# A change to a kernel

A Trainium2 kernel in raw Bass. Each change is traced through the code before it is run; then its result is given, and at the end why.

## The inputs

The reference program's inputs, by name, type and shape:

~~~text
x: float32 [32, 32, 512]
itok_B_0_23: int32 [32]
itok_B_0_2: int32 [32]
L0_cond_W: float32 [512, 512]
L0_cond_b: float32 [512]
L0_cond_lora_As: float32 [32, 512, 16]
L0_cond_lora_Bs: float32 [32, 16, 512]
L0_attn_Wq: float32 [512, 512]
L0_attn_Wk: float32 [512, 128]
L0_attn_Wv: float32 [512, 128]
L0_attn_Wo: float32 [512, 512]
L0_attn_cos: float32 [512, 16]
L0_attn_sin: float32 [512, 16]
L0_cond2_W: float32 [512, 512]
L0_cond2_lora_A: float32 [5, 512, 32]
L0_cond2_lora_B_w: float32 [512, 32]
L0_ffn_router_w: float32 [4, 512]
L0_ffn_A: float32 [4, 16, 512]
L0_ffn_B: float32 [4, 512, 16]
~~~

## The kernel

This version passes the check below. Parts that the changes do not touch are left out, as marked.

~~~python
from contextlib import ExitStack
import numpy as np
import concourse.bass as bass
from concourse import mybir
F32 = mybir.dt.float32
F32R = mybir.dt.float32r
I32 = mybir.dt.int32
ALU = mybir.AluOpType
ACT = mybir.ActivationFunctionType
AX = mybir.AxisListType
P = 128
B, T, D = 32, 32, 512
KT = D // P
G = 4
SEQ = B // G
TOK = SEQ * T
TT = TOK // P
HD, NG, PH = 16, 8, 4
R1, R2 = 16, 32
SLOTS, LABELS = 32, 5
E, R = 4, 16
EW = E * R + E
PAIRS = SEQ // 2
NEG = -3.0e38
STEPS = 9
POOL_SLOTS, ACT_SLOTS = 3, 2
C_ID, C_SEL, C_CAUSAL, C_KG, C_SLOT, C_LABEL, C_TRI, C_SIGN, C_N = 0, 128, 384, 416, 420, 428, 432, 464, 465
M_CS, M_BIAS, M_SMALL = 0, 2 * T, 2 * T + KT
M_N = M_SMALL + C_N - C_CAUSAL
W_RAT, W_BW, W_A2T, W_BT, W_N = 0, KT * EW, KT * EW + KT * P, KT * EW + KT * P + 2 * D, KT * EW + KT * P + 3 * D
def rope_rows():
    p = np.arange(P)
    return HD * (NG // 2 * (p // 64) + p % 32 // 8) + 8 * (p // 32 % 2) + p % 8
# ... lines 34 to 49 left out
def program(nc, xt, xn, idt, wt, wq, wkv, wo, w2, mix_in, small_in, lA, lB, consts, out):
    ctx = ExitStack()
    with ctx:
        def sb(name, shape, dt=F32):
            return ctx.enter_context(nc.sbuf_tensor(name, shape, dt))
        def sem(name):
            return ctx.enter_context(nc.semaphore(name))
        K = sb("K", [P, C_CAUSAL])
# ... lines 58 to 61 left out
        WT = [sb(f"WT{i}", [P, KT, D], F32R) for i in "hl"]
        Wqn = sb("Wqn", [P, KT, D])
        Wq = [sb(f"Wq{i}", [P, KT, PH, P], F32R) for i in "hl"]
        Wkv = [sb(f"Wkv{i}", [P, KT, 2, P], F32R) for i in "hl"]
        Won = Wqn
        Wo = [sb(f"Wo{i}", [P, PH, D], F32R) for i in "hl"]
        BT = [sb("BTh", [P, D], F32R),
              sb("BTl", [P, D], F32R)]
        RL = sb("RL", [P, LABELS, KT, EW])
        RS = sb("RS", [P, SEQ, KT, EW])
# ... lines 72 to 93 left out
        PT = sb("PT", [P, 2, 4, P])
        RTT = PT[0:EW].rearrange("p i s n -> p (i s n)")[:, 0:D]
# ... lines 96 to 99 left out
        RAT = early[:, W_RAT:W_BW].rearrange("p (c n) -> p c n", c=KT)
# ... lines 101 to 103 left out
        x1T = sb("x1T", [P, TT, KT, P])
        Wkvn = x1T[:].rearrange("p t (k n) m -> p (t k) n m", n=2)
        still = sb("still", [P, P])
        mid = sb("mid", [P, TT, EW])
# ... lines 108 to 117 left out
        bank = [ctx.enter_context(nc.psum_tensor(f"bank{i}", [P, 512], F32)) for i in range(8)]
        FR, SMALL, SC, YB, ZB, XB = bank[0:2], bank[2], bank[3:5], bank[5], bank[6], bank[7]
        d_ids, d_K, d_mix, d_kv, d_o, d_w2, d_small, d_bt, d_xres, d_rs, d_slot_pool, d_slot_act = map(
            sem, "d_ids d_K d_mix d_kv d_o d_w2 d_small d_bt d_xres d_rs d_slot_pool d_slot_act".split())
        d_W = [sem(f"d_W{k}") for k in range(KT)]
        d_q = [sem(f"d_q{k}") for k in range(2)]
# ... lines 124 to 126 left out
        RTT_ps, RTT_sb, C4_ps, C4_sb, RL_ps, RL_sb, BT_h, zeroed, signed, blank = map(
            sem, "RTT_ps RTT_sb C4_ps C4_sb RL_ps RL_sb BT_h zeroed signed blank".split())
        WT_h, WT_l, Wq_h, Wq_l, Wkv_h, Wkv_l, Wo_h, Wo_l, BT_l, xT_h, xT_l, yT_h, yT_l, cT_l = map(
            sem, "WT_h WT_l Wq_h Wq_l Wkv_h Wkv_l Wo_h Wo_l BT_l xT_h xT_l yT_h yT_l cT_l".split())
        h_ps, h_sb, y_half, y_ps, q_ps, q_sb, kv_ps, kv_sb, kx_sb, k_sin, q_sin, k_cos, q_cos = map(
            sem, "h_ps h_sb y_half y_ps q_ps q_sb kv_ps kv_sb kx_sb k_sin q_sin k_cos q_cos".split())
# ... lines 133 to 140 left out
        COS, SIN = mix[:, M_CS:M_CS + T], mix[:, M_CS + T:M_CS + 2 * T]
        bias = mix[:, M_BIAS:M_BIAS + KT]
        def small(col, n):
            return mix[:, M_SMALL + col - C_CAUSAL:M_SMALL + col - C_CAUSAL + n]
        def flat(ap):
            return ap.rearrange("p a b -> p (a b)")
        def load_slots(eng, g, seqs, arrived):
            for s in seqs:
                slot = eng.value_load(ids[0:1, 0, g * SEQ + s:g * SEQ + s + 1], min_val=0, max_val=SLOTS - 1)
                eng.dma_start(A1[g % 2][:, s].rearrange("p r k -> p (r k)"),
                              lA[bass.ds(slot, 1)].rearrange("a p n -> p (a n)")).then_inc(arrived, 16)
                eng.dma_start(B1[g % 2][R1 * s:R1 * (s + 1), :],
                              lB[bass.ds(slot, 1)].rearrange("a r o -> (a r) o")).then_inc(arrived, 16)
        block = ctx.enter_context(nc.Block())
        @block.sync
        def _(sp):
            xf = xn.rearrange("(g t s) u d -> g t (s u) d", g=G, t=TT)
            of = out.rearrange("(g t s) u d -> g t (s u) d", g=G, t=TT)
            def load_x_half(g, h):
                sp.dma_start(xF[g % 2][:, 2 * h:2 * h + 2], xt[g, :, 2 * h:2 * h + 2]).then_inc(d_x[g % 2][h], 16)
            def load_x(g):
                if g >= 2:
                    sp.wait_ge(h_ps, g - 1)
                    sp.wait_ge(xT_l, 2 * (g - 1))
                for h in range(2):
                    load_x_half(g, h)
            def load_labels(g):
                if g:
                    sp.wait_ge(mid_ps, TT * g)
                else:
                    sp.wait_ge(RL_sb, KT)
                    sp.wait_ge(BT_l, 1)
                for s in range(SEQ):
                    label = sp.value_load(ids[0:1, 1, g * SEQ + s:g * SEQ + s + 1], min_val=0, max_val=LABELS - 1)
                    sp.dma_start(RS[:, s].rearrange("p k n -> p (k n)"),
                                 RL[:, bass.ds(label, 1)].rearrange("p a k n -> p (a k n)")).then_inc(d_rs, 16)
            def load_xres(g):
                if g:
                    sp.wait_ge(x1_sb, TT * g)
                for t in range(TT):
                    sp.dma_start(xres[:, t, :], xf[g, t]).then_inc(d_xres, 16)
            def next_slots(g):
                if g >= 2:
                    sp.wait_ge(h_ps, g - 1)
                    sp.wait_ge(y_ps, 2 * (g - 1))
                load_slots(sp, g, range(SEQ), d_slot[g % 2])
            def load_w(k):
                sp.dma_start(Wn[:, k], wt[k]).then_inc(d_W[k], 16)
            def load_ids():
                sp.dma_start(ids[:], idt).then_inc(d_ids, 16)
            def load_wq(i):
                sp.dma_start(Wqn[:, 2 * i:2 * i + 2], wq[:, 2 * i:2 * i + 2]).then_inc(d_q[i], 16)
            def load_constants():
                sp.dma_start(K[:], consts[:, 0:C_CAUSAL]).then_inc(d_K, 16)
            def load_mix():
                sp.dma_start(mix[:], mix_in).then_inc(d_mix, 16)
            def first_slots():
                sp.wait_ge(d_ids, 16)
                load_slots(sp, 0, range(POOL_SLOTS + ACT_SLOTS, SEQ), d_slot[0])
            def load_wkv():
                sp.dma_start(Wkvn, wkv).then_inc(d_kv, 16)
            def load_w2():
                sp.wait_ge(WT_l, KT)
                sp.dma_start(W2[:], w2).then_inc(d_w2, 16)
            def load_small():
                sp.dma_start(early[:, 0:W_BT], small_in[:, 0:W_BT]).then_inc(d_small, 16)
            def load_wo():
                sp.wait_ge(Wq_l, KT)
                sp.dma_start(Won[:], wo).then_inc(d_o, 16)
            def load_b():
                sp.dma_start(Btn, small_in[:, W_BT:W_N]).then_inc(d_bt, 16)
            def store_tile(g, t):
                sp.wait_ge(fin_sb, TT * g + t + 1)
                sp.dma_start(of[g, t], x1[:, g % 2, t, :]).then_inc(d_out[g % 2], 16)
            load_ids()
            load_x_half(0, 0)
            load_x_half(0, 1)
            load_w(3)
            load_mix()
            first_slots()
            load_wkv()
            load_x(1)
            load_small()
            load_w2()
            load_wo()
            load_x(2)
            load_b()
            load_constants()
            next_slots(1)
            load_x(3)
            next_slots(2)
            next_slots(3)
            load_xres(0)
            load_labels(0)
            load_labels(1)
            load_xres(1)
            store_tile(0, 0)
            load_xres(2)
            store_tile(0, 1)
            load_labels(2)
            store_tile(1, 0)
            load_xres(3)
            store_tile(1, 1)
            load_labels(3)
            store_tile(2, 0)
            store_tile(2, 1)
            store_tile(3, 0)
            store_tile(3, 1)
            for i in range(2):
                sp.wait_ge(d_out[i], 16 * TT * G // 2)
        @block.scalar
        def _(act):
            def load_w(k):
                act.dma_start(Wn[:, k], wt[k]).then_inc(d_W[k], 16)
            def load_wq(i):
                act.dma_start(Wqn[:, 2 * i:2 * i + 2], wq[:, 2 * i:2 * i + 2]).then_inc(d_q[i], 16)
            def first_slot(i):
                act.wait_ge(d_ids, 16)
                load_slots(act, 0, [POOL_SLOTS + i], d_slot_act)
            def copy(dst, src):
                return nc.scalar.copy(dst, src)
            def load_exp():
                act.wait_ge(zeroed, 1)
                nc.scalar.activation(gs[:], gr[:], ACT.Exp)
            def x_high(g, h):
                act.wait_ge(d_x[g % 2][h], 16 * (g // 2 + 1))
                if g:
                    act.wait_ge(y_ps, 2 * g)
                copy(flat(xT[0][:, 2 * h:2 * h + 2]), flat(xF[g % 2][:, 2 * h:2 * h + 2])).then_inc(xT_h, 1)
            def w_high(k):
                act.wait_ge(d_W[k], 16)
                copy(WT[0][:, k], Wn[:, k]).then_inc(WT_h, 1)
            def wq_high(c):
                act.wait_ge(d_q[c // 2], 16)
                copy(flat(Wq[0][:, c]), Wqn[:, c]).then_inc(Wq_h, 1)
            def wo_high(h):
                act.wait_ge(d_o, 16)
                copy(Wo[0][:, h], Won[:, h]).then_inc(Wo_h, 1)
            def y_high(g, h):
                if g == 0:
                    act.wait_ge(d_mix, 16)
                act.wait_ge(y_ps, 2 * g + h + 1)
                for c in (2 * h, 2 * h + 1):
                    nc.scalar.activation(yS[0][:, c, :], FR[h][:, (c % 2) * TOK:(c % 2 + 1) * TOK], ACT.Identity,
                                         bias=bias[:, c:c + 1]).then_inc(yT_h, 1)
            def swap(dst, src):
                for r in range(0, P, 32):
                    i = copy(dst[r:r + 32], src[r ^ 32:(r ^ 32) + 32])
                return i
            def q_swap(g, h):
                act.wait_ge(q_ps, 2 * g + h + 1)
                swap(flat(qx[:, 2 * h:2 * h + 2]), FR[h][:]).then_inc(q_sb, 1)
            def kv_copy(g):
                act.wait_ge(kv_ps, g + 1)
                copy(flat(kv[:]), SMALL[:]).then_inc(kv_sb, 1)
            def k_swap(g):
                swap(kx[:], SMALL[:, 0:TOK]).then_inc(kx_sb, 1)
            def v_copy(g):
                act.wait_ge(vs_ps, g + 1)
                copy(Vbd[:].rearrange("p s h n -> p (s h n)"), SMALL[:]).then_inc(vbd_sb, 1)
            def rtt_copy():
                act.wait_ge(RTT_ps, 1)
                copy(RTT, YB[0:EW]).then_inc(RTT_sb, 1)
            def b_high():
                act.wait_ge(d_bt, 16)
                nc.scalar.mul(BT[0][:], Btn, 4.0).then_inc(BT_h, 1)
            def rl_copy(k, src):
                act.wait_ge(RL_ps, k + 1)
                copy(RL[:, :, k], src[:, 0:LABELS * EW].rearrange("p (l n) -> p l n", l=LABELS)).then_inc(RL_sb, 1)
            def exp(g, j):
                act.wait_ge(shifted, PAIRS * g + j + 1)
                nc.scalar.activation(flat(ex[:, j]), flat(sm[:, j % 2]), ACT.Exp, scale=HD ** -0.5).then_inc(exped, 1)
            def pt_copy(g, j, src):
                act.wait_ge(pt_ps, PAIRS * g + j + 1)
                copy(flat(PT[:, j % 2]), src[:]).then_inc(pt_sb, 1)
            def ctx_high(g, r, src):
                act.wait_ge(ctx_ps, 2 * g + r + 1)
                copy(cT[0][:, :, 4 * r:4 * r + 4, :].rearrange("p h s t -> p s h t"),
                     src[:].rearrange("p (s h t) -> p s h t", s=4, h=PH)).then_inc(ctx_sb, 1)
            def x1_cols(g, t, src):
                act.wait_ge(x1T_ps, TT * g + t + 1)
                copy(flat(x1T[:, t]), src[:]).then_inc(x1T_sb, 1)
            def last_cols(half, src):
                act.wait_ge(x1T_ps, TT * G + half)
                copy(flat(x1T[:, 1, 2 * half:2 * half + 2]), src[:, 0:D // 2]).then_inc(x1T_sb, 1)
            def gate_exp(g, ts, n=0):
                act.wait_ge(g_step, STEPS * (g + n) + 4)
                nc.scalar.activation(flat(le[:, ts]), flat(lm[:, ts]), ACT.Exp).then_inc(g_exp, 1)
            def mgT_copy(g, ts, src):
                act.wait_ge(mgT_ps, TT * g + ts.stop)
                copy(mgT[:, ts], src[:, 2 * P:4 * P].rearrange("p (t n) -> p t n", t=TT)[:, ts]).then_inc(mgT_h, ts.stop - ts.start)
            load_w(0)
            load_w(1)
            load_w(2)
            load_exp()
            first_slot(0)
            x_high(0, 0)
            w_high(0)
            first_slot(1)
            w_high(1)
            x_high(0, 1)
            w_high(2)
            load_wq(0)
            w_high(3)
            load_wq(1)
            wq_high(0)
            wq_high(1)
            wq_high(2)
            wq_high(3)
            y_high(0, 0)
            y_high(0, 1)
            x_high(1, 0)
            rtt_copy()
            x_high(1, 1)
            q_swap(0, 0)
            q_swap(0, 1)
            kv_copy(0)
            b_high()
            k_swap(0)
            rl_copy(0, ZB)
            wo_high(0)
            wo_high(1)
            rl_copy(1, YB)
            v_copy(0)
            rl_copy(2, XB)
            exp(0, 0)
            wo_high(2)
            y_high(1, 0)
            y_high(1, 1)
            x_high(2, 0)
            x_high(2, 1)
            rl_copy(3, ZB)
            exp(0, 1)
            exp(0, 2)
            kv_copy(1)
            k_swap(1)
            wo_high(3)
            q_swap(1, 0)
            exp(0, 3)
            pt_copy(0, 0, ZB)
            pt_copy(0, 1, YB)
            q_swap(1, 1)
            pt_copy(0, 2, YB)
            ctx_high(0, 0, ZB)
            pt_copy(0, 3, XB)
            exp(1, 0)
            ctx_high(0, 1, ZB)
            v_copy(1)
            y_high(2, 0)
            exp(1, 1)
            y_high(2, 1)
            x_high(3, 0)
            x_high(3, 1)
            x1_cols(0, 0, XB)
            x1_cols(0, 1, YB)
            pt_copy(1, 0, ZB)
            exp(1, 2)
            pt_copy(1, 1, YB)
            gate_exp(0, slice(0, TT))
            q_swap(2, 0)
            kv_copy(2)
            mgT_copy(0, slice(0, TT), XB)
            k_swap(2)
            ctx_high(1, 0, ZB)
            exp(1, 3)
            q_swap(2, 1)
            pt_copy(1, 2, YB)
            pt_copy(1, 3, XB)
            ctx_high(1, 1, ZB)
            exp(2, 0)
            v_copy(2)
            exp(2, 1)
# ... lines 413 to 428 left out
            pt_copy(2, 3, XB)
            ctx_high(2, 1, ZB)
            exp(3, 0)
            v_copy(3)
            exp(3, 1)
            pt_copy(3, 0, FR[0])
            x1_cols(2, 0, XB)
            x1_cols(2, 1, YB)
            exp(3, 2)
            pt_copy(3, 1, FR[1])
            exp(3, 3)
            ctx_high(3, 0, ZB)
            pt_copy(3, 2, FR[0])
            gate_exp(2, slice(0, TT))
            pt_copy(3, 3, FR[1])
            ctx_high(3, 1, SMALL)
            x1_cols(3, 0, SC[0])
            mgT_copy(2, slice(0, TT), XB)
            gate_exp(3, slice(0, 1))
            last_cols(0, FR[0])
            last_cols(1, FR[1])
            gate_exp(3, slice(1, 2), 1)
            mgT_copy(3, slice(0, 1), SC[0])
            mgT_copy(3, slice(1, 2), SC[1])
        @block.gpsimd
        def _(pool):
            def norm(g, j):
                pool.wait_ge(recip, PAIRS * g + j + 1)
                nc.gpsimd.tensor_tensor(ex[:, j], ex[:, j],
                                        ri[:, j, :, None].broadcast_to((P, 2 * NG, T)), ALU.mult).then_inc(normed, 1)
            def shift(g, j):
                pool.wait_ge(maxed, PAIRS * g + j + 1)
                nc.gpsimd.tensor_tensor(sm[:, j % 2], sm[:, j % 2], mx[:, j, :, None].broadcast_to((P, 2 * NG, T)),
                                        ALU.subtract).then_inc(shifted, 1)
            def k_times_cos(g):
                if g == 0:
                    pool.wait_ge(d_mix, 16)
                pool.wait_ge(kv_sb, g + 1)
                nc.gpsimd.tensor_tensor(qkc[:, PH].rearrange("p (s t) -> p s t", t=T), kv[:, 0].rearrange("p (s t) -> p s t", t=T),
                                        COS[:, None, :].broadcast_to((P, SEQ, T)), ALU.mult).then_inc(k_cos, 1)
            def k_times_sin(g):
                if g == 0:
                    pool.wait_ge(signed, 1)
                pool.wait_ge(kx_sb, g + 1)
                nc.gpsimd.tensor_tensor(qks[:, PH].rearrange("p (s t) -> p s t", t=T), kx[:].rearrange("p (s t) -> p s t", t=T),
                                        sin2[:, None, :].broadcast_to((P, SEQ, T)), ALU.mult).then_inc(k_sin, 1)
            def k_sum(g):
                pool.wait_ge(k_sin, g + 1)
                pool.wait_ge(k_cos, g + 1)
                nc.gpsimd.tensor_tensor(kr[:], qkc[:, PH], qks[:, PH], ALU.add).then_inc(k_rope, 1)
            def q_sum(g, h):
                pool.wait_ge(q_sin, 2 * g + h + 1)
                pool.wait_ge(q_cos, 2 * g + h + 1)
                s = slice(2 * h, 2 * h + 2)
                nc.gpsimd.tensor_tensor(qr[:, :, s, :].rearrange("p s h t -> p h s t"),
                                        qkc[:, s].rearrange("p h (s t) -> p h s t", t=T),
                                        qks[:, s].rearrange("p h (s t) -> p h s t", t=T), ALU.add).then_inc(q_rope, 1)
            def k_blocks(g, r):
                pool.wait_ge(k_rope, g + 1)
                nc.gpsimd.tensor_tensor(Kbd[:, 4 * r:4 * r + 4],
                                        kr[:, 4 * T * r:4 * T * (r + 1)].rearrange("p (s t) -> p s t", t=T)[:, :, None].broadcast_to((P, 4, NG // 2, T)),
                                        small(C_KG, NG // 2)[:, None, :, None].broadcast_to((P, 4, NG // 2, T)), ALU.mult).then_inc(kbd_sb, 1)
            def wkv_high():
                pool.wait_ge(d_kv, 16)
                nc.gpsimd.tensor_copy(Wkv[0][:], Wkvn).then_inc(Wkv_h, 1)
            def wkv_low():
                pool.wait_ge(Wkv_h, 1)
                nc.gpsimd.tensor_tensor(Wkv[1][:], Wkvn, Wkv[0][:].bitcast(F32), ALU.subtract).then_inc(Wkv_l, 1)
            def wo_low(h):
                pool.wait_ge(Wo_h, h + 1)
                nc.gpsimd.tensor_tensor(Wo[1][:, h], Won[:, h], Wo[0][:, h].bitcast(F32), ALU.subtract).then_inc(Wo_l, 1)
            def first_slots():
                pool.wait_ge(d_ids, 16)
                load_slots(pool, 0, range(POOL_SLOTS), d_slot_pool)
            first_slots()
            wkv_high()
            wkv_low()
            q_sum(0, 0)
            k_times_sin(0)
            k_times_cos(0)
            k_sum(0)
            k_blocks(0, 0)
            q_sum(0, 1)
            wo_low(0)
            shift(0, 0)
            wo_low(1)
            wo_low(2)
            k_blocks(0, 1)
            shift(0, 1)
            shift(0, 2)
            norm(0, 0)
            norm(0, 1)
            k_times_cos(1)
            k_times_sin(1)
            norm(0, 2)
            shift(0, 3)
            k_sum(1)
            wo_low(3)
            k_blocks(1, 0)
            q_sum(1, 0)
            norm(0, 3)
            q_sum(1, 1)
            shift(1, 0)
            norm(1, 0)
            k_blocks(1, 1)
            shift(1, 1)
            shift(1, 2)
            norm(1, 1)
            shift(1, 3)
            norm(1, 2)
            q_sum(2, 0)
            norm(1, 3)
            k_times_cos(2)
            k_times_sin(2)
            k_sum(2)
            q_sum(2, 1)
            k_blocks(2, 0)
            shift(2, 0)
            k_blocks(2, 1)
            shift(2, 1)
            norm(2, 0)
            norm(2, 1)
            shift(2, 2)
            shift(2, 3)
            norm(2, 2)
            q_sum(3, 0)
            norm(2, 3)
            k_times_cos(3)
            q_sum(3, 1)
            k_times_sin(3)
            k_sum(3)
            k_blocks(3, 0)
            k_blocks(3, 1)
            shift(3, 0)
            shift(3, 1)
            norm(3, 0)
            norm(3, 1)
            shift(3, 2)
            shift(3, 3)
            norm(3, 2)
            norm(3, 3)
        @block.vector
        def _(dve):
            V = nc.vector
            def x_low(g, h):
                dve.wait_ge(xT_h, 2 * g + h + 1)
                V.tensor_tensor(flat(xT[1][:, 2 * h:2 * h + 2]), flat(xF[g % 2][:, 2 * h:2 * h + 2]),
                                flat(xT[0][:, 2 * h:2 * h + 2].bitcast(F32)), ALU.subtract).then_inc(xT_l, 1)
            def w_low(k):
                dve.wait_ge(WT_h, k + 1)
                V.tensor_tensor(WT[1][:, k], Wn[:, k], WT[0][:, k].bitcast(F32), ALU.subtract).then_inc(WT_l, 1)
            def y_low(g, h):
                dve.wait_ge(yT_h, KT * g + 2 * h + 2)
                for c in (2 * h, 2 * h + 1):
                    V.scalar_tensor_tensor(out=yS[1][:, c], in0=FR[h][:, (c % 2) * TOK:(c % 2 + 1) * TOK], scalar=bias[:, c:c + 1],
                                           in1=yS[0][:, c].bitcast(F32), op0=ALU.add, op1=ALU.subtract).then_inc(yT_l, 1)
            def wq_low(c):
                dve.wait_ge(Wq_h, c + 1)
                V.tensor_tensor(flat(Wq[1][:, c]), Wqn[:, c], flat(Wq[0][:, c].bitcast(F32)), ALU.subtract).then_inc(Wq_l, 1)
            def sine_sign():
                dve.wait_ge(d_mix, 16)
                V.tensor_tensor(sin2[:], SIN, small(C_SIGN, 1).broadcast_to((P, T)), ALU.mult).then_inc(signed, 1)
            def c4_blocks():
                dve.wait_ge(C4_ps, 1)
                V.tensor_tensor(C4, XB[:, None, 0:EW].broadcast_to((P, 4, EW)),
                                small(C_LABEL, 4)[:, :, None].broadcast_to((P, 4, EW)), ALU.mult).then_inc(C4_sb, 1)
            def b_low():
                dve.wait_ge(BT_h, 1)
                V.scalar_tensor_tensor(out=BT[1][:], in0=Btn, scalar=4.0, in1=BT[0][:].bitcast(F32),
                                       op0=ALU.mult, op1=ALU.subtract).then_inc(BT_l, 1)
            def ctx_low(g, r, src):
                dve.wait_ge(ctx_sb, 2 * g + r + 1)
                V.tensor_tensor(cT[1][:, :, 4 * r:4 * r + 4, :].rearrange("p h s t -> p s h t"),
                                src[:].rearrange("p (s h t) -> p s h t", s=4, h=PH),
                                cT[0][:, :, 4 * r:4 * r + 4, :].bitcast(F32).rearrange("p h s t -> p s h t"),
                                ALU.subtract).then_inc(cT_l, 1)
            def adapter_mask(g):
                if g == 0:
                    dve.wait_ge(d_mix, 16)
                dve.wait_ge(h_ps, g + 1)
                V.tensor_tensor(hT[:].rearrange("p (q e t) -> p q e t", e=2, t=T),
                                SMALL[:, 0:2 * T].rearrange("p (e t) -> p e t", e=2)[:, None].broadcast_to((P, SEQ // 2, 2, T)),
                                small(C_SLOT, SEQ).rearrange("p (q e) -> p q e", e=2)[:, :, :, None].broadcast_to((P, SEQ // 2, 2, T)),
                                ALU.mult).then_inc(h_sb, 1)
            def mask(g, j):
                dve.wait_ge(sc_ps, PAIRS * g + j + 1)
                if g or j >= 2:
                    dve.wait_ge(exped, PAIRS * g + j - 1)
                V.tensor_tensor(sm[:, j % 2], SC[j % 2][:].rearrange("p (a s) -> p a s", s=T),
                                small(C_CAUSAL, T)[:, None].broadcast_to((P, 2 * NG, T)), ALU.add).then_inc(masked, 1)
            def top(g, j):
                dve.wait_ge(masked, PAIRS * g + j + 1)
                V.tensor_reduce(mx[:, j], sm[:, j % 2], AX.X, ALU.max).then_inc(maxed, 1)
            def sums(g, j):
                dve.wait_ge(exped, PAIRS * g + j + 1)
                V.tensor_reduce(su[:, j], ex[:, j], AX.X, ALU.add).then_inc(summed, 1)
                dve.wait_ge(summed, PAIRS * g + j + 1)
                V.reciprocal(ri[:, j], su[:, j]).then_inc(recip, 1)
            def q_cosine(g, h):
                s = slice(2 * h, 2 * h + 2)
                dve.wait_ge(q_sb, 2 * g + h + 1)
                if g:
                    dve.wait_ge(q_rope, 2 * g)
                V.tensor_tensor(qkc[:, s].rearrange("p h (s t) -> p (h s) t", t=T), FR[h][:].rearrange("p (a t) -> p a t", t=T),
                                COS[:, None, :].broadcast_to((P, 2 * SEQ, T)), ALU.mult).then_inc(q_cos, 1)
            def q_sine(g, h):
                s = slice(2 * h, 2 * h + 2)
                dve.wait_ge(q_sb, 2 * g + h + 1)
                if g:
                    dve.wait_ge(q_rope, 2 * g)
                else:
                    dve.wait_ge(signed, 1)
                V.tensor_tensor(qks[:, s].rearrange("p h (s t) -> p (h s) t", t=T), qx[:, s].rearrange("p h (s t) -> p (h s) t", t=T),
                                sin2[:, None, :].broadcast_to((P, 2 * SEQ, T)), ALU.mult).then_inc(q_sin, 1)
            def residual(g, t, src):
                dve.wait_ge(wo_ps, TT * g + t + 1)
                dve.wait_ge(d_xres, 16 * (TT * g + TT))
                if g >= 2:
                    dve.wait_ge(d_out[g % 2], 16 * TT * (g // 2))
                V.tensor_tensor(x1[:, g % 2, t], src[:], xres[:, t], ALU.add).then_inc(x1_sb, 1)
            def last_residual(half, src):
                dve.wait_ge(wo_ps, TT * G + half)
                cols = slice(D // 2 * half, D // 2 * (half + 1))
                V.tensor_tensor(x1[:, 1, 1, cols], src[:, 0:D // 2], xres[:, 1, cols], ALU.add).then_inc(x1_sb, 1)
            def gate_step(ins):
                ins.then_inc(g_step, 1)
            def gate_rank(g, ts, src, n=0):
                nt = ts.stop - ts.start
                dve.wait_ge(mid_ps, TT * g + ts.stop)
                V.tensor_copy(mid[:, ts], src[:, 0:2 * P].rearrange("p (t n) -> p t n", t=TT)[:, ts, 0:EW]).then_inc(mid_sb, 1)
                dve.wait_ge(mid_sb, g + n + 1)
                lg = mid[:, ts, E * R:EW]
                of_j, of_e = lg[:, :, None, :].broadcast_to((P, nt, E, E)), lg[:, :, :, None].broadcast_to((P, nt, E, E))
                gate_step(V.tensor_reduce(m1[:, ts], lg, AX.X, ALU.max))
                gate_step(V.tensor_tensor(above[:, ts, :, 0], of_j, of_e, ALU.is_ge))
                gate_step(V.tensor_tensor(above[:, ts, :, 1], of_j, of_e, ALU.is_gt))
                dve.wait_ge(g_step, STEPS * (g + n) + 1)
                gate_step(V.tensor_tensor(lm[:, ts], lg, m1[:, ts, None].broadcast_to((P, nt, E)), ALU.subtract))
                dve.wait_ge(g_step, STEPS * (g + n) + 3)
                gate_step(V.tensor_tensor(above[:, ts], above[:, ts], small(C_TRI, 2 * E * E)[:, None].rearrange(
                    "p a (e c j) -> p a e c j", e=E, c=2).broadcast_to((P, nt, E, 2, E)), ALU.mult))
                dve.wait_ge(g_step, STEPS * (g + n) + 5)
                gate_step(V.tensor_reduce(rk[:, ts], above[:, ts].rearrange("p t e c j -> p t e (c j)"), AX.X, ALU.add))
            def gate_weigh(g, ts, n=0):
                dve.wait_ge(g_step, STEPS * (g + n) + 6)
                dve.wait_ge(g_exp, g + n + 1)
                gate_step(V.scalar_tensor_tensor(out=gw[:, ts], in0=rk[:, ts], scalar=1.5, in1=le[:, ts],
                                                 op0=ALU.is_lt, op1=ALU.mult))
                dve.wait_ge(g_step, STEPS * (g + n) + 7)
                gate_step(V.tensor_reduce(gs[:, ts], gw[:, ts], AX.X, ALU.add))
                dve.wait_ge(g_step, STEPS * (g + n) + 8)
                gate_step(V.reciprocal(gr[:, ts], gs[:, ts]))
            def gate_rows(g, t, n=0):
                dve.wait_ge(g_step, STEPS * (g + n) + 9)
                for i in range(2):
                    V.scalar_tensor_tensor(out=mg[:, t, i].rearrange("p (e r) -> p e r", e=E),
                                           in0=mid[:, t, 0:E * R].rearrange("p (e r) -> p e r", e=E), scalar=gr[:, t:t + 1],
                                           in1=gw[:, t, :, None].broadcast_to((P, E, R)), op0=ALU.mult,
                                           op1=ALU.mult).then_inc(g_mid, 1)
            def mgT_low(g, ts, src):
                dve.wait_ge(mgT_h, TT * g + ts.stop)
                V.tensor_tensor(mgT[E * R:P, ts], src[E * R:P, 2 * P:4 * P].rearrange("p (t n) -> p t n", t=TT)[:, ts],
                                mgT[E * R:P, ts].bitcast(F32), ALU.subtract).then_inc(mgT_l, ts.stop - ts.start)
            def finish(g, t, src):
                dve.wait_ge(dl_ps, TT * g + t + 1)
                V.tensor_tensor(x1[:, g % 2, t], src[:], x1[:, g % 2, t], ALU.add).then_inc(fin_sb, 1)
            V.memset(still[:], 0.0).then_inc(blank, 1)
            V.memset(gr[:], 0.0).then_inc(zeroed, 1)
            x_low(0, 0)
            w_low(0)
            w_low(1)
            x_low(0, 1)
            w_low(2)
            w_low(3)
            sine_sign()
            adapter_mask(0)
            wq_low(0)
            wq_low(1)
            wq_low(2)
            wq_low(3)
            y_low(0, 0)
            y_low(0, 1)
            c4_blocks()
            x_low(1, 0)
            q_cosine(0, 0)
            x_low(1, 1)
            q_sine(0, 0)
            q_sine(0, 1)
            q_cosine(0, 1)
            mask(0, 0)
            top(0, 0)
            b_low()
            adapter_mask(1)
            sums(0, 0)
            mask(0, 1)
            top(0, 1)
            y_low(1, 0)
            y_low(1, 1)
            mask(0, 2)
            top(0, 2)
            sums(0, 1)
            x_low(2, 0)
            sums(0, 2)
            mask(0, 3)
            x_low(2, 1)
            top(0, 3)
            q_cosine(1, 0)
            q_sine(1, 0)
            sums(0, 3)
            q_sine(1, 1)
            q_cosine(1, 1)
            ctx_low(0, 0, ZB)
            mask(1, 0)
            mask(1, 1)
            top(1, 0)
            ctx_low(0, 1, ZB)
            sums(1, 0)
            adapter_mask(2)
            top(1, 1)
            residual(0, 0, XB)
            y_low(2, 0)
            mask(1, 2)
            y_low(2, 1)
            mask(1, 3)
            top(1, 2)
            residual(0, 1, YB)
            x_low(3, 0)
            sums(1, 1)
            gate_rank(0, slice(0, TT), XB)
            gate_weigh(0, slice(0, TT))
            gate_rows(0, 0)
            gate_rows(0, 1)
            top(1, 3)
            sums(1, 2)
            q_cosine(2, 0)
            mgT_low(0, slice(0, TT), XB)
            q_sine(2, 0)
            x_low(3, 1)
            ctx_low(1, 0, ZB)
            sums(1, 3)
            finish(0, 0, XB)
            finish(0, 1, YB)
            q_cosine(2, 1)
            q_sine(2, 1)
            mask(2, 0)
            top(2, 0)
            ctx_low(1, 1, ZB)
            sums(2, 0)
            mask(2, 1)
            top(2, 1)
            residual(1, 0, XB)
            adapter_mask(3)
            mask(2, 2)
            mask(2, 3)
            sums(2, 1)
            top(2, 2)
            top(2, 3)
            residual(1, 1, YB)
            y_low(3, 0)
            y_low(3, 1)
            sums(2, 2)
            gate_rank(1, slice(0, TT), XB)
            gate_weigh(1, slice(0, TT))
            gate_rows(1, 0)
            sums(2, 3)
            gate_rows(1, 1)
            q_cosine(3, 0)
            q_sine(3, 0)
            q_cosine(3, 1)
            q_sine(3, 1)
            mgT_low(1, slice(0, TT), XB)
            finish(1, 0, XB)
            finish(1, 1, YB)
            ctx_low(2, 0, ZB)
# ... lines 803 to 840 left out
        def _(pe):
            def mm(dst, lhsT, rhs, start, stop):
                return nc.tensor.matmul(dst, lhsT, rhs, start=start, stop=stop)
            def mm3(dst, lhsT, rhs, start, stop):
                mm(dst, lhsT[0], rhs[0], start, False)
                mm(dst, lhsT[0], rhs[1], False, False)
                return mm(dst, lhsT[1], rhs[0], False, stop)
            def keep_clock(n, dst):
                pe.wait_ge(blank, 1)
                for _ in range(n):
                    mm(dst[:, 0:P], still[:], still[:], True, True)
            def tr(dst, src, n=P):
                return nc.tensor.transpose(dst, src, ident[0:n, 0:n])
            def adapter_in(g):
                pe.wait_ge(d_slot[g % 2], 16 * 2 * (SEQ * (g // 2 + 1) - (0 if g % 2 else POOL_SLOTS + ACT_SLOTS)))
                if g == 0:
                    pe.wait_ge(d_slot_pool, 16 * 2 * POOL_SLOTS)
                    pe.wait_ge(d_slot_act, 16 * 2 * ACT_SLOTS)
                for h in range(2):
                    pe.wait_ge(d_x[g % 2][h], 16 * (g // 2 + 1))
                w = A1[g % 2][:].rearrange("p s r k -> p (s r) k")
                if g:
                    pe.wait_ge(vbd_sb, g)
                for k in range(KT):
                    for q in range(SEQ // 2):
                        i = mm(SMALL[2 * R1 * q:2 * R1 * (q + 1), 0:2 * T], w[:, 2 * R1 * q:2 * R1 * (q + 1), k],
                               xF[g % 2][:, k, 2 * T * q:2 * T * (q + 1)], k == 0, k == KT - 1)
                i.then_inc(h_ps, 1)
            def y_product(c, k, u, r, first=False):
                nc.tensor.matmul(FR[c // 2][:, (c % 2) * TOK:(c % 2 + 1) * TOK], WT[u][:, k, P * c:P * (c + 1)], xT[r][:, k],
                                 start=first, stop=False, skip_group_check=True)
            def y_first(k):
                pe.wait_ge(WT_h, k + 1)
                pe.wait_ge(xT_h, k // 2 + 1)
                for c in range(KT):
                    y_product(c, k, 0, 0, c % 2 == 0 and k == 0)
            def y_first_low(k):
                pe.wait_ge(xT_l, k // 2 + 1)
                for c in range(KT):
                    y_product(c, k, 0, 1)
                pe.wait_ge(WT_l, k + 1)
                for c in range(KT):
                    y_product(c, k, 1, 0)
            def y_base(g, c):
                pe.wait_ge(xT_l, 2 * (g + 1))
                pe.wait_ge(q_cos, 2 * (g - 1) + c // 2 + 1)
                for k in range(KT):
                    y_product(c, k, 0, 0, c % 2 == 0 and k == 0)
                    y_product(c, k, 0, 1)
                    y_product(c, k, 1, 0)
            def y_adapter(g, h):
                if h:
                    pe.wait_ge(y_half, g + 1)
                else:
                    pe.wait_ge(h_sb, g + 1)
                for n in range(2):
                    for e in ((1, 0) if h else (0, 1)):
                        rows, b = slice(P // 2 * e, P // 2 * (e + 1)), e ^ h
                        i = nc.tensor.matmul(FR[b][:, n * TOK + P * e:n * TOK + P * (e + 1)],
                                             B1[g % 2][rows, P * (2 * b + n):P * (2 * b + n + 1)], hT[rows, P * e:P * (e + 1)],
                                             start=False, stop=True, skip_group_check=True)
                        if h and n:
                            i.then_inc(y_ps, 1)
                if h == 0:
                    i.then_inc(y_half, 1)
            def q_tile(g, q):
                if g == 0:
                    pe.wait_ge(Wq_l, KT)
                pe.wait_ge(yT_l, KT * (g + 1))
                dst = FR[q // 2][:, (q % 2) * TOK:(q % 2 + 1) * TOK]
                for c in range(KT):
                    i = mm3(dst, [w[:, c, q] for w in Wq], [z[:, c] for z in yS], c == 0, c == KT - 1)
                if q % 2:
                    i.then_inc(q_ps, 1)
            def kv_tile(g, n):
                if g == 0:
                    pe.wait_ge(Wkv_l, 1)
                pe.wait_ge(yT_l, KT * (g + 1))
                for c in range(KT):
                    i = mm3(SMALL[:, TOK * n:TOK * (n + 1)], [w[:, c, n] for w in Wkv], [z[:, c] for z in yS], c == 0, c == KT - 1)
                if n:
                    i.then_inc(kv_ps, 1)
            def v_spread(g):
                if g == 0:
                    pe.wait_ge(d_K, 16)
                pe.wait_ge(kx_sb, g + 1)
                for s in range(SEQ):
                    for a in range(4):
                        i = mm(SMALL[T * a:T * (a + 1), 64 * s:64 * (s + 1)], kv[:, 1, T * s:T * (s + 1)],
                               K[:, C_SEL + 64 * a:C_SEL + 64 * (a + 1)], True, True)
                i.then_inc(vs_ps, 1)
            def fold_router():
                pe.wait_ge(d_small, 16)
                pe.wait_ge(d_w2, 16)
                for c in range(KT):
                    i = mm(YB[0:EW], RAT[:, c], W2[:, c], c == 0, c == KT - 1)
                i.then_inc(RTT_ps, 1)
            def fold_label_b():
                for c in range(KT):
                    i = mm(XB[:, 0:EW], Bw4[:, c], RAT[:, c], c == 0, c == KT - 1)
                i.then_inc(C4_ps, 1)
            def fold_labels(k, dst):
                pe.wait_ge(RTT_sb, 1)
                pe.wait_ge(C4_sb, 1)
                pe.wait_ge(d_K, 16)
                if k == 3:
                    pe.wait_ge(RL_sb, 1)
                mm(dst[:, 0:LABELS * EW], RTT[:, P * k:P * (k + 1)], ident[0:EW, None, 0:EW].broadcast_to((EW, LABELS, EW)), True, False)
                mm(dst[:, 0:4 * EW], A2T[:, 0, k], C4.rearrange("p l n -> p (l n)"), False, False)
                mm(dst[:, 4 * EW:LABELS * EW], A2T[:, 1, k], C4[:, 3], False, True).then_inc(RL_ps, 1)
            def scores(g, r):
                pe.wait_ge(q_rope, 2 * g + 2)
                if g or r:
                    pe.wait_ge(masked, PAIRS * g + 2 * r)
                pe.wait_ge(kbd_sb, 2 * g + r + 1)
                for s in range(4):
                    for i in range(2):
                        rows = slice(P // 2 * i, P // 2 * (i + 1))
                        m = mm(SC[i][:, P * s:P * (s + 1)], qr[rows, 4 * r + s].rearrange("p h t -> p (h t)"),
                               Kbd[rows, 4 * r + s].rearrange("p g t -> p (g t)"), True, True)
                        if s == 3:
                            m.then_inc(sc_ps, 1)
            def p_transposes(g, j, dst):
                if g == 0 and j < 2:
                    pe.wait_ge(RL_sb, KT)
                if 0 < g < G - 1 and j >= 2:
                    pe.wait_ge(fin_sb, TT * g)
                pe.wait_ge(normed, PAIRS * g + j + 1)
                for s in range(4):
                    i = tr(dst[:, P * s:P * (s + 1)], flat(ex[:, j])[:, P * s:P * (s + 1)])
                i.then_inc(pt_ps, 1)
            def context(g, r, dst):
                pe.wait_ge(pt_sb, PAIRS * g + 2 * (r + 1))
                pe.wait_ge(vbd_sb, g + 1)
                if r:
                    pe.wait_ge(cT_l, 2 * g + 1)
                for s in range(4):
                    for q in range(NG // 2):
                        half, rows = q // 2, slice(2 * T * (q % 2), 2 * T * (q % 2 + 1))
                        i = mm(dst[2 * HD * q:2 * HD * (q + 1), P * s:P * (s + 1)], Vbd[rows, 4 * r + s, half],
                               PT[rows, half, s], True, True)
                i.then_inc(ctx_ps, 1)
            def project(g, t, half, dst):
                pe.wait_ge(cT_l, 2 * g + t + 1)
                if g == 0:
                    pe.wait_ge(Wo_l, PH)
                for h in (2 * half, 2 * half + 1):
                    i = mm3(dst[:], [c[:, h, 4 * t:4 * t + 4].rearrange("p s t -> p (s t)") for c in cT],
                            [w[:, h] for w in Wo], h == 0, h == PH - 1)
                if half:
                    i.then_inc(wo_ps, 1)
            def project_cols(half, dst):
                pe.wait_ge(cT_l, 2 * G)
                cols = slice(D // 2 * half, D // 2 * (half + 1))
                for h in range(PH):
                    i = mm3(dst[:, 0:D // 2], [c[:, h, SEQ // 2:SEQ].rearrange("p s t -> p (s t)") for c in cT],
                            [w[:, h, cols] for w in Wo], h == 0, h == PH - 1)
                i.then_inc(wo_ps, 1)
            def last_transposes(half, dst):
                pe.wait_ge(x1_sb, TT * G + half)
                for k in range(2):
                    i = tr(dst[:, P * k:P * (k + 1)], x1[:, 1, 1, P * (2 * half + k):P * (2 * half + k + 1)])
                i.then_inc(x1T_ps, 1)
            def x1_transposes(g, t, dst):
                pe.wait_ge(x1_sb, TT * g + t + 1)
                for k in range(KT):
                    i = tr(dst[:, P * k:P * (k + 1)], x1[:, g % 2, t, P * k:P * (k + 1)])
                i.then_inc(x1T_ps, 1)
            def mid_logits(g, t, dst):
                pe.wait_ge(x1T_sb, TT * g + t + 1 + (g == G - 1 and t))
                pe.wait_ge(d_rs, 16 * SEQ * (g + 1))
                for k in range(KT):
                    for s in range(4):
                        i = mm(dst[T * s:T * (s + 1), P * t:P * t + EW], x1T[:, t, k, T * s:T * (s + 1)], RS[:, 4 * t + s, k],
                               k == 0, k == KT - 1)
                i.then_inc(mid_ps, 1)
            def mid_transpose(g, t, dst):
                pe.wait_ge(g_mid, 2 * (TT * g + t + 1))
                tr(dst[:, P * (TT + t):P * (TT + t + 1)], flat(mg[:, t])).then_inc(mgT_ps, 1)
            def delta(g, t, dst, copied=TT):
                pe.wait_ge(mgT_l, TT * g + copied)
                if g == 0:
                    pe.wait_ge(BT_l, 1)
                mm(dst[:], mgT[:, t], BT[0][:], True, False)
                mm(dst[:], mgT[:, t], BT[1][:], False, True).then_inc(dl_ps, 1)
# ... lines 1026 to 1175 left out
def kernel(**inputs):
# ... lines 1177 to 1179 left out
    def tiles(w):
        return w.reshape(KT, P, -1).transpose(1, 0, 2)
# ... lines 1182 to 1184 left out
    bw4 = np.tile(tiles(bw), (1, 1, 4)).reshape(P, -1)
    a2t = np.concatenate([a2[i:i + 4].transpose(0, 2, 1).reshape(4 * R2, D) for i in range(2)], 1)
    bt = np.tile(fB.transpose(0, 2, 1).reshape(E * R, D), (2, 1))
# ... lines 1188 to 1206 left out
    for name, v in laid:
        arrays[name] = np.ascontiguousarray(v)
        args.append(nc.dram_tensor(name, arrays[name].shape, mybir.dt.from_np(arrays[name].dtype), kind="ExternalInput").ap())
    args.append(nc.dram_tensor("out", (B, T, D), F32, kind="ExternalOutput").ap())
# ... lines 1211 to 1214 left out
~~~

## The check

Each version is built for the chip and then run in the instruction-level simulator with its race detector on. The run must end, and the outputs must be finite and agree with the reference within bounds. A version can fail by a data race, a semaphore race, a deadlock, NaN or inf, wrong values, a read of memory that it has not written, or a refusal by the build. The simulator fills memory that was never written with NaN and refuses most reads of bytes that still belong to an earlier tile.

## Change 1, to the kernel above

~~~diff
--- before.py
+++ after.py
@@ -273,6 +273,9 @@
             def wq_high(c):
                 act.wait_ge(d_q[c // 2], 16)
                 copy(flat(Wq[0][:, c]), Wqn[:, c]).then_inc(Wq_h, 1)
+            def wkv_high(i):
+                act.wait_ge(d_kv, 16)
+                copy(Wkv[0][:, 2 * i:2 * i + 2], Wkvn[:, 2 * i:2 * i + 2]).then_inc(Wkv_h, 1)
             def wo_high(h):
                 act.wait_ge(d_o, 16)
                 copy(Wo[0][:, h], Won[:, h]).then_inc(Wo_h, 1)
@@ -347,6 +350,8 @@
             wq_high(1)
             wq_high(2)
             wq_high(3)
+            wkv_high(0)
+            wkv_high(1)
             y_high(0, 0)
             y_high(0, 1)
             x_high(1, 0)
@@ -488,31 +493,17 @@
                 nc.gpsimd.tensor_tensor(Kbd[:, 4 * r:4 * r + 4],
                                         kr[:, 4 * T * r:4 * T * (r + 1)].rearrange("p (s t) -> p s t", t=T)[:, :, None].broadcast_to((P, 4, NG // 2, T)),
                                         small(C_KG, NG // 2)[:, None, :, None].broadcast_to((P, 4, NG // 2, T)), ALU.mult).then_inc(kbd_sb, 1)
-            def wkv_high():
-                pool.wait_ge(d_kv, 16)
-                nc.gpsimd.tensor_copy(Wkv[0][:], Wkvn).then_inc(Wkv_h, 1)
-            def wkv_low():
-                pool.wait_ge(Wkv_h, 1)
-                nc.gpsimd.tensor_tensor(Wkv[1][:], Wkvn, Wkv[0][:].bitcast(F32), ALU.subtract).then_inc(Wkv_l, 1)
-            def wo_low(h):
-                pool.wait_ge(Wo_h, h + 1)
-                nc.gpsimd.tensor_tensor(Wo[1][:, h], Won[:, h], Wo[0][:, h].bitcast(F32), ALU.subtract).then_inc(Wo_l, 1)
             def first_slots():
                 pool.wait_ge(d_ids, 16)
                 load_slots(pool, 0, range(POOL_SLOTS), d_slot_pool)
             first_slots()
-            wkv_high()
-            wkv_low()
             q_sum(0, 0)
             k_times_sin(0)
             k_times_cos(0)
             k_sum(0)
             k_blocks(0, 0)
             q_sum(0, 1)
-            wo_low(0)
             shift(0, 0)
-            wo_low(1)
-            wo_low(2)
             k_blocks(0, 1)
             shift(0, 1)
             shift(0, 2)
@@ -523,7 +514,6 @@
             norm(0, 2)
             shift(0, 3)
             k_sum(1)
-            wo_low(3)
             k_blocks(1, 0)
             q_sum(1, 0)
             norm(0, 3)
@@ -585,6 +575,13 @@
             def wq_low(c):
                 dve.wait_ge(Wq_h, c + 1)
                 V.tensor_tensor(flat(Wq[1][:, c]), Wqn[:, c], flat(Wq[0][:, c].bitcast(F32)), ALU.subtract).then_inc(Wq_l, 1)
+            def wkv_low(i):
+                dve.wait_ge(Wkv_h, i + 1)
+                V.tensor_tensor(Wkv[1][:, 2 * i:2 * i + 2], Wkvn[:, 2 * i:2 * i + 2], Wkv[0][:, 2 * i:2 * i + 2].bitcast(F32),
+                                ALU.subtract).then_inc(Wkv_l, 1)
+            def wo_low(h):
+                dve.wait_ge(Wo_h, h + 1)
+                V.tensor_tensor(Wo[1][:, h], Won[:, h], Wo[0][:, h].bitcast(F32), ALU.subtract).then_inc(Wo_l, 1)
             def sine_sign():
                 dve.wait_ge(d_mix, 16)
                 V.tensor_tensor(sin2[:], SIN, small(C_SIGN, 1).broadcast_to((P, T)), ALU.mult).then_inc(signed, 1)
@@ -706,6 +703,8 @@
             wq_low(1)
             wq_low(2)
             wq_low(3)
+            wkv_low(0)
+            wkv_low(1)
             y_low(0, 0)
             y_low(0, 1)
             c4_blocks()
@@ -717,6 +716,10 @@
             q_cosine(0, 1)
             mask(0, 0)
             top(0, 0)
+            wo_low(0)
+            wo_low(1)
+            wo_low(2)
+            wo_low(3)
             b_low()
             adapter_mask(1)
             sums(0, 0)
@@ -914,7 +917,7 @@
                     i.then_inc(q_ps, 1)
             def kv_tile(g, n):
                 if g == 0:
-                    pe.wait_ge(Wkv_l, 1)
+                    pe.wait_ge(Wkv_l, 2)
                 pe.wait_ge(yT_l, KT * (g + 1))
                 for c in range(KT):
                     i = mm3(SMALL[:, TOK * n:TOK * (n + 1)], [w[:, c, n] for w in Wkv], [z[:, c] for z in yS], c == 0, c == KT - 1)
~~~

### Trace

1. The diff, hunk by hunk.
 - ACT gains `wkv_high(i)`: reads half of `Wkvn`, writes half of `Wkv[0]`, waits `d_kv`, increments `Wkv_h`.
 - The ACT list gains `wkv_high(0)`, `wkv_high(1)` between `wq_high(3)` and `y_high(0, 0)`.
 - Pool loses `wkv_high`, `wkv_low`, `wo_low` and all six of their calls.
 - DVE gains `wkv_low(i)` (waits `Wkv_h`, writes `Wkv[1]`, increments `Wkv_l`) and `wo_low(h)` (waits `Wo_h`, writes `Wo[1]`, increments `Wo_l`).
 - The DVE list gains `wkv_low(0)`, `wkv_low(1)` after `wq_low(3)`, and `wo_low(0)` to `wo_low(3)` after `top(0, 0)`, before `b_low()`.
 - PE: `kv_tile` waits `Wkv_l` at 2 instead of 1.

2. Shapes of the Wkv halves. `x1T` is [128, 2, 4, 128]. The view `"p t (k n) m -> p (t k) n m"` with n=2 gives `Wkvn` as [128, 4, 2, 128], the shape of `Wkv[0]`. For i=0 the slice is 0:2, for i=1 it is 2:4, so together they cover all four KT entries. Each half is 512 elements per partition on source and destination. Both sides are SBUF, and ACT and DVE may read and write SBUF. The subtract reads `Wkv[0]` through `.bitcast(F32)` as the removed Pool form did. The operands are legal.

3. Counts of the Wkv semaphores. `Wkv_h` gets 1 from each `wkv_high`, total 2. `wkv_low(0)` waits 1 and `wkv_low(1)` waits 2, both from one engine's ordered instructions, so each value names one half. `Wkv_l` ends at 2, and `pe.wait_ge(Wkv_l, 2)` covers both halves. A wait left at 1 would have been short, and the last hunk raises it.

4. Can the early placement stall? `wkv_high(0)` waits `d_kv` at 16, from `load_wkv()` on SP, which stands after `first_slots()` and needs only `d_ids`. Nothing from ACT is required. On DVE, `wkv_low` stands before `y_low(0, 0)`, and ACT reaches `wkv_high` before `y_high(0, 0)`. `adapter_mask(0)` stands before `wkv_low` too, so group 0's `h_sb` is not held up. This portion moves forward.

5. Is `Wkvn` overwritten before `wkv_low` reads it? It aliases `x1T`, first overwritten by `x1_cols(0, 0, XB)`. That waits `x1T_ps`, behind `x1_sb`, behind `wo_ps`, and the attention chain behind that goes through `kbd_sb`, `k_rope`, `kv_sb` and `kv_ps`. `kv_tile(0, …)` holds `pe.wait_ge(Wkv_l, 2)`, so the overwrite is ordered after the reads.

6. Values of the Wo low parts. `wo_low(h)` waits `Wo_h` at h+1 and the increments total 4, matching `pe.wait_ge(Wo_l, PH)` with PH=4. `Won` is `Wqn`, reloaded under `sp.wait_ge(Wq_l, KT)`. That needs `wq_low(3)`, earlier on DVE. The load itself can arrive.

7. Now the placement of the four `wo_low` calls. Does ACT produce `Wo_h` = 4 without anything that DVE issues later? ACT's printed list after `b_high()` is: `k_swap(0)`, `rl_copy(0, ZB)`, `wo_high(0)`, `wo_high(1)`, `rl_copy(1, YB)`, `v_copy(0)`, `rl_copy(2, XB)`, `exp(0, 0)`, `wo_high(2)`, `y_high(1, 0)`, `y_high(1, 1)`, `x_high(2, 0)`, `x_high(2, 1)`, `rl_copy(3, ZB)`, `exp(0, 1)`, `exp(0, 2)`, `kv_copy(1)`, `k_swap(1)`, `wo_high(3)`.
 - `wo_low(0)` and `wo_low(1)` need `Wo_h` at 1 and 2, which ACT gives early.
 - `wo_low(2)` needs 3. Before `wo_high(2)` ACT must pass `exp(0, 0)`, waiting `shifted` at 1. `shift(0, 0)` on Pool waits `maxed` at 1, from `top(0, 0)`, which stands before the `wo_low` calls on DVE. This one is met.
 - `wo_low(3)` needs 4, given only by `wo_high(3)`.

8. Following ACT from `wo_high(2)` to `wo_high(3)`: the next is `y_high(1, 0)`, which does `act.wait_ge(y_ps, 2 * g + h + 1)`, that is 3. `y_ps` rises in `y_adapter(g, 1)` at n=1 only, once per e, two per group. After group 0 it is 2, so 3 needs `y_adapter(1, 1)`. That waits `y_half` at 2, from `y_adapter(1, 0)`, which waits `h_sb` at 2. `h_sb` is incremented by `adapter_mask`, once per group: group 0 gave 1, and `adapter_mask(1)` gives 2.

9. Where is `adapter_mask(1)`? The DVE list after the change reads `top(0, 0)`, `wo_low(0)` … `wo_low(3)`, `b_low()`, `adapter_mask(1)`. DVE executes its own list in order, and its queue is strict FIFO per the Trainium skill (TensorE page), so `adapter_mask(1)` cannot get past the wait in `wo_low(3)`. The circle is closed: DVE at `wo_low(3)` waits for `wo_high(3)`; ACT at `y_high(1, 0)` waits for `y_ps` 3; PE waits for `h_sb` 2; DVE's `adapter_mask(1)` stands behind `wo_low(3)`.

10. Was this absent before? `wo_low(3)` stood on Pool after `k_sum(1)`, so DVE reached `adapter_mask(1)` and `top(0, 1)` with no wait on `Wo_h`. The change creates the dependency. A second circle lies behind it: `exp(0, 1)` waits `shifted` 2, so `maxed` 2, so `top(0, 1)`, also behind `wo_low(3)`.

11. Could the omitted lines break it? The omitted PE issue list can only choose when `y_adapter(1, …)` is issued. Its printed definition holds the `h_sb` wait. The ACT and DVE lists are printed through the relevant positions. Omitted DVE lines 803 to 840 come later in that queue and cannot help.

12. Weighing. The Wkv move is sound in shape, count and ordering. The `wo_low(3)` position gives a cycle across DVE, ACT and PE that does not depend on timing, met during group 0. No race or unwritten read was found ahead of it. The forecast is a deadlock, with DVE stopped at `Wo_h` >= 4 while it holds 3.

Verdict before the run: it deadlocks (chance of passing: 2 in 100).

### Result

The version deadlocked.

~~~text
DeadlockException: Deadlock detected!
simulate(): machine quiescent with 60 timeline(s) still parked — deadlock:
  core 0 I-1147: parked on SemWait { wait: SyncWait { sync_type: semaphore, id: 153, ant_name: Some("y_ps"), wait_mode: sem_ge_imm, wait_value: Some(3), wait_reg: None }, receive_overhead_ns: 8 }
  core 0 I-1420: parked on SemWait { wait: SyncWait { sync_type: semaphore, id: 170, ant_name: Some("maxed"), wait_mode: sem_ge_imm, wait_value: Some(2), wait_reg: None }, receive_overhead_ns: 35 }
[cut]
~~~

## Trying a fix

Steps 8 to 10 found it: I-1147's `y_ps` >= 3 is ACT in `y_high(1, 0)`, and I-1420's `maxed` >= 2 is Pool in `shift(0, 1)`. Both need DVE work behind `wo_low(3)`. ACT has passed `wo_high(2)`, so only that call must move later.

~~~diff
--- before.py
+++ after.py
@@ -720,5 +720,4 @@
             wo_low(1)
             wo_low(2)
-            wo_low(3)
             b_low()
             adapter_mask(1)
@@ -736,4 +735,5 @@
             x_low(2, 1)
             top(0, 3)
+            wo_low(3)
             q_cosine(1, 0)
             q_sine(1, 0)
~~~

`q_cosine(1, 0)` already waits `q_sb` 3 from `q_swap(1, 0)`, which ACT issues after `wo_high(3)`, so `wo_low(3)` just before it adds no circle. `project(0, …)` needs `ctx_low(0, 0)` anyway, later on DVE. `Wo_l` still reaches 4. What remains is a race hidden by the deadlock, if a left-out line leaned on Pool's former waits; that looks unlikely. Chance of passing: 90 in 100.

The patched version passed the check.

The run confirms that moving `wo_low(3)` alone ends the deadlock and that no race shows on the patched lines; the patched version was not run on a chip. The patch cures the fault and leaves the change's purpose whole. It gives up only the early place of the fourth `Wo` low part in DVE's queue. Directly behind `q_cosine(1, 0)` would serve too, since that waits on the same ACT queue past `wo_high(3)`.

## Why change 1 failed

The deciding rule is a wait cycle over in-order queues: a wait may not stand in a queue ahead of work that its own producer needs. The waits are in the code, and the Trainium skill (TensorE page) gives DVE and ACT strict FIFO queues. Before the change `wo_low(3)` ran on Pool after `k_sum(1)`, so `adapter_mask(1)` and `top(0, 1)` never stood behind it. A chip would hang likewise, since the skill's page on debugging hangs names unsatisfiable semaphore waits as a cause (not run).

The trace in hindsight. Steps 8 and 9 decided it and hold: the message shows the wait that they name. Step 10's second circle, through `exp(0, 1)`, fits the other parked wait, and moving the one call removes both. The patched version keeps the halved `Wkv` copies and the wait `Wkv_l` at 2, so the check raised no objection to steps 2 to 5. It also keeps `wo_low(0)` to `wo_low(2)` where the change put them, which agrees with step 7 for the first three. Step 11 did not need the left-out PE list: wherever it issues `y_adapter(1, 0)`, the printed definition waits `h_sb` at 2, and the only printed increment of `h_sb` is in `adapter_mask`.

To carry over. When a block of work with a wait moves to another engine's in-order queue, trace the increments that each of its waits counts back through the producer's queue and the waits that stand there, and check that nothing on that path needs an instruction that now stands behind the wait.
